# A change to a kernel

A Trainium2 kernel in raw Bass. Each change is traced through the code before it is run; then its result is given, and at the end why.

## The inputs

From the reference program:

~~~python
kernel_name = 'mk_decoder_preln_d2_seqx_r4_5e934d'
~~~

The reference program's inputs, by name, type and shape:

~~~text
x: float32 [8, 512, 256]
ctx_1024: float32 [8, 512, 256]
fside_BxSxS2_0: float32 [8, 512, 512]
mask_BxSxS2_ik1: int32 [8, 512, 512]
L0_attn_Wq: float32 [256, 256]
L0_attn_bq: float32 [256]
L0_attn_Wk: float32 [256, 256]
L0_attn_bk: float32 [256]
L0_attn_Wv: float32 [256, 256]
L0_attn_bv: float32 [256]
L0_attn_Wo: float32 [256, 256]
L0_attn_bo: float32 [256]
L0_xattn_w_q: float32 [256, 256]
L0_xattn_w_kv: float32 [512, 256]
L0_xattn_w_out: float32 [256, 256]
L0_xattn_b_out: float32 [256]
L0_ffn_w_gate: int32 [768, 256]
L0_ffn_w_up: int32 [768, 256]
L0_ffn_w_down: int32 [256, 768]
L1_attn_q_w: float32 [256, 256]
L1_attn_q_b: float32 [256]
L1_attn_kv_w: float32 [256, 512]
L1_attn_kv_b: float32 [512]
L1_attn_o_w: float32 [256, 256]
L1_attn_o_b: float32 [256]
L1_xattn_wq_k: float32 [256, 256]
L1_xattn_wq_b: float32 [256]
L1_xattn_wk_k: float32 [256, 256]
L1_xattn_wk_b: float32 [256]
L1_xattn_wv_k: float32 [256, 256]
L1_xattn_wv_b: float32 [256]
L1_xattn_wo_k: float32 [256, 256]
L1_xattn_wo_b: float32 [256]
L1_ffn_w1: float32 [1024, 256]
L1_ffn_w2: float32 [256, 1024]
~~~

## The kernel

This version passes the check below. Parts that the changes do not touch are left out, as marked.

~~~python
from contextlib import ExitStack
import numpy as np
import concourse.bass as bass
from concourse import mybir
from concourse.alu_op_type import AluOpType as ALU
ACT = mybir.ActivationFunctionType
AX = mybir.AxisListType
F32 = mybir.dt.float32
BF16 = mybir.dt.bfloat16
I32 = mybir.dt.int32
P = 128
B, S, D, H = 8, 512, 256, 16
DH = D // H
T = S // P
F = D // P
G = H // 4
# ... lines 17 to 19 left out
NPART = 6 * DH
R_POS = NPART
R_MAX = NPART + 2
K_MAX, K_ALL = NPART + 2, NPART + 5
Q_PARTS = (0, 0, 1, 1, 0, 2)
K_PARTS = (0, 1, 0, 1, 2, 0)
ISCALE = 1.0 / DH ** 0.5
NEG_CAUSAL = -float(2.0 ** 100)
NEG_MASK = 999292928.0 / ISCALE
MAGIC = 12582912.0
NW = 3
class Phase:
    def __init__(self, name, n, src, dst, causal=False, rope=False, cross=False, weighted=False):
        self.name, self.n, self.src, self.dst = name, n, src, dst
        self.causal, self.rope, self.cross, self.weighted = causal, rope, cross, weighted
        self.w = n % 2
    def q0(self, kt):
        return P * kt if self.causal else 0
    def keys(self, qt):
        return P * (qt + 1) if self.causal else S
# ... lines 40 to 90 stand in the diff
    def __init__(self, steps):
        self.n = {}
        total = {}
        for t, step in enumerate(steps):
            for item in order_of(step):
                kind = item[0]
                keys = [kind] + ["ring"] * (kind in RING_ITEMS)
                self.n[(t, item)] = {key: total.get(key, 0) for key in keys}
                for key in keys:
                    total[key] = total.get(key, 0) + 1
        self.total = total
    def ring(self, t, item):
        return self.n[(t, item)]["ring"]
    def count(self, t, item):
# ... lines 105 to 110 stand in the diff
            "probs_made values_made acc_saved inv_made neg1_made neg2_made neg3_made neg_made max_rows_in y_out "
            "mask_in0 mask_in1 mask_made g_in0 g_in1 g_in2 g_in3 pool_weighed dve_weighed slope_in").split()
    def __init__(self, nc, ctx, dram, group):
        self.nc, self.dram, self.group = nc, dram, group
        def sb(name, shape, dt):
# ... lines 116 to 125 left out
        self.tri_kq = sb("tri_kq", [P, P], BF16)
        self.diag = sb("diag", [P, P], BF16)
        self.qs = sb("qs", [P, 2, H, S], BF16)
        self.ks = sb("ks", [P, 2, H, S], BF16)
        self.v = sb("v", [P, 2, T, H, 32], F32)
        self.probs = sb("probs", [P, 2, 4, S], F32)
        self.xin = sb("xin", [P, T, D], F32)
# ... lines 133 to 158 left out
            self.diag2 = sb("diag2", [P, P], BF16)
            self.gT = sb("gT", [P, T, S], F32)
            self.maskT = sb("maskT", [P, 2, T, S], BF16)
# ... lines 162 to 167 left out
        self.sem = {name: ctx.enter_context(nc.semaphore(f"{name}_{group}")) for name in self.SEMS}
        self.setup_sem = [ctx.enter_context(nc.semaphore(f"setup{i}_{group}")) for i in range(3)]
    def setup(self, phases):
        nc, d, s = self.nc, self.dram, self.setup_sem
        loads, made, _ = s
        with nc.Block() as block:
            @block.sync
            def _(sp):
                n = 0
                def load(dst, src):
                    nonlocal n
                    sp.dma_start(dst, src).then_inc(loads, 16)
# ... lines 180 to 189 left out
                load(self.tri_kq[:], d["mats"][2])
                load(self.diag[:], d["mats"][3])
                if self.group == 0:
                    load(self.cos[:], d["rope"][0])
                    load(self.sin[:], d["rope"][1])
                else:
                    load(self.diag2[:], d["mats"][4])
                for par in range(2):
                    load(self.ks[R_POS:K_ALL, par, :, :], d["key_rows"])
                    load(self.qs[R_POS:R_MAX, par, :, :], d["slopes"][0])
                sp.wait_ge(loads, n)
            @block.vector
            def _(dve):
                nc.vector.memset(self.mhalf[:], -0.5).then_inc(made, 1)
                if self.group == 1:
                    nc.vector.memset(self.ones_right[:, 0:16], 0.0).then_inc(made, 1)
# ... lines 206 to 214 stand in the diff
        with nc.Block() as block:
            @block.sync
            def _(sp):
                self.sync_program(sp, steps, pl)
            @block.gpsimd
            def _(pool):
                self.pool_program(pool, steps, pl)
            @block.scalar
            def _(act):
                self.act_program(act, steps, pl)
            @block.vector
            def _(dve):
                self.dve_program(dve, steps, pl)
            @block.tensor
            def _(pe):
                self.pe_program(pe, steps, pl)
        self.clear(self.sem.values())
    def fill_wait(self, pe, k):
        if k >= NW:
            pe.wait_ge(self.sem[f"free{k % NW}"], k // NW)
    def filled_wait(self, eng, k):
        eng.wait_ge(self.sem["filled"], k + 1)
    def freed(self, ins, k):
        ins.then_inc(self.sem[f"free{k % NW}"], 1)
    def taken_wait(self, eng, pl, t, item):
        if pl.has(t, item):
            k = pl.ring(t, item)
            eng.wait_ge(self.sem[f"free{k % NW}"], k // NW + 1)
    def pe_past(self, eng, pl, t, item):
        if pl.has(t, item):
            eng.wait_ge(self.sem["filled"], pl.ring(t, item) + 1)
    def sync_program(self, sp, steps, pl):
        d, s = self.dram, self.sem
        news = [t for t, st in enumerate(steps) if st.new]
# ... lines 249 to 251 left out
        for t, st in enumerate(steps):
            if st.new:
                ph, b, par = st.new
                n = news.index(t)
                if n:
                    sp.wait_ge(s["xn_made"], n)
                    sp.wait_ge(s["xres_made"], n)
                sp.dma_start(self.xin[:], d[ph.src][b].rearrange("(t p) f -> p t f", p=P)).then_inc(s["x_in"], 16)
                if ph.cross:
                    self.pe_past(sp, pl, t - 1, ("v", 1))
                    sp.dma_start(self.ctxT[:], d["ctxT"][b].rearrange("(f p) c -> p f c", p=P)).then_inc(s["ctx_in"], 16)
                if self.group == 1:
                    if self.units_before(steps, t):
                        sp.wait_ge(s["values_made"], self.units_before(steps, t))
                    sp.dma_start(self.qs[R_POS:R_MAX, par, :, :], d["slopes"][1 if ph.n == 2 else 0]).then_inc(s["slope_in"], 16)
            if st.unit and st.unit[0].weighted and not (t and steps[t - 1].unit[0].weighted):
                for kt in range(T):
                    sp.dma_start(self.gT[:, kt, :], d["gT"][st.unit[1], kt * P:(kt + 1) * P, :]).then_inc(s[f"g_in{kt}"], 16)
                    g_n[kt] += 1
            for item in order_of(st):
                kind = item[0]
                if kind == "out" and item[1] == 1:
                    ph, b, par = st.tail
                    self.taken_wait(sp, pl, t, ("out", 1))
                    sp.dma_start(d[ph.dst][b].rearrange("(t p) f -> p t f", p=P), self.y[:]).then_inc(s["y_out"], 16)
                    y_n += 1
# ... lines 278 to 288 stand in the diff
                        sp.wait_ge(s["values_made"], self.units_before(steps, t))
                    stack = self.qs if x == "q" else self.ks
                    for j, part in enumerate(Q_PARTS if x == "q" else K_PARTS):
                        sp.dma_start(stack[DH * j:DH * j + DH, par, :, :],
                                     scr[part].rearrange("(h i) c -> i h c", i=DH)).then_inc(s[f"stack_{x}_in"], 16)
                elif kind == "mask":
                    ph, b, par = st.new
# ... lines 296 to 300 left out
                    src = (d["maskT"] if i < 4 else d["mask"])[b, (i % 4) * P:(i % 4 + 1) * P, :]
                    sp.dma_start(self.mask_raw[:, masks % 2, :], src).then_inc(s[f"mask_in{masks % 2}"], 16)
                    masks += 1
                elif kind == "negT":
                    ph, b, par = st.unit if item[1] == "unit" else st.new
                    n = pl.count(t, item)
                    self.taken_wait(sp, pl, t, item)
# ... lines 308 to 313 left out
                elif kind == "values" and st.unit[0].weighted and item[1] >= 12 and t + 1 < len(steps) \
                        and steps[t + 1].unit and steps[t + 1].unit[0].weighted:
                    kt = item[1] - 12
                    U = pl.count(t, ("weigh", item[1]))
                    sp.wait_ge(s["pool_weighed"], U + 1)
                    sp.wait_ge(s["dve_weighed"], U + 1)
                    sp.dma_start(self.gT[:, kt, :], d["gT"][steps[t + 1].unit[1], kt * P:(kt + 1) * P, :]).then_inc(s[f"g_in{kt}"], 16)
                    g_n[kt] += 1
        tot = pl.total
        if news:
            sp.wait_ge(s["x_in"], 16 * len(news))
# ... lines 325 to 327 left out
            sp.wait_ge(s["stack_q_in"], 96 * len(news))
            sp.wait_ge(s["stack_k_in"], 96 * len(news))
            if self.group == 1:
                sp.wait_ge(s["slope_in"], 16 * len(news))
        if tot.get("negT"):
            sp.wait_ge(s["max_rows_in"], 48 * tot["negT"])
        if y_n:
            sp.wait_ge(s["y_out"], 16 * y_n)
    def pool_program(self, pool, steps, pl):
        nc, s = self.nc, self.sem
        news = [t for t, st in enumerate(steps) if st.new]
        for t, st in enumerate(steps):
            for item in order_of(st):
                kind = item[0]
                if kind == "stats":
                    n = news.index(t)
                    pool.wait_ge(s["stats_made"], 2 * n + 2)
                    nc.gpsimd.tensor_scalar(self.veps[:], self.mv[:, :, 1], EPS, None, ALU.add).then_inc(s["eps_added"], 1)
                    pool.wait_ge(s["eps_added"], n + 1)
                    nc.gpsimd.tensor_tensor(self.rstd[:], self.veps[:], self.mhalf[:], ALU.pow).then_inc(s["rstd_made"], 1)
                elif kind == "xT" and item[1] == 1:
                    ph, b, par = st.new
                    if self.units_before(steps, t):
                        pool.wait_ge(s["values_made"], self.units_before(steps, t))
                    nc.gpsimd.memset(self.v[:, par, :, :, 16:32], 0.0 if ph.weighted else 1.0).then_inc(s["v_init"], 1)
# ... lines 353 to 367 left out
                elif kind == "res":
                    ph, b, par = st.new
                    self.taken_wait(pool, pl, t, ("out", 1))
# ... lines 371 to 373 left out
                elif kind == "weigh":
                    u = item[1]
                    U = pl.count(t, item)
                    kt = u % T
                    pool.wait_ge(s["probs_made"], 2 * (self.units_before(steps, t) + u) + 1)
                    pool.wait_ge(s[f"g_in{kt}"], 16 * self.g_loads(steps, t))
                    if U:
                        pool.wait_ge(s["values_made"], self.units_before(steps, t) + u)
                    nc.gpsimd.tensor_tensor(self.wprobs[:, 0:2, :], self.probs[:, u % 2, 0:2, :],
                                            self.gT[:, kt:kt + 1, :].broadcast_to([P, 2, S]), ALU.mult).then_inc(s["pool_weighed"], 1)
    def units_before(self, steps, t):
        return 16 * sum(bool(q.unit) for q in steps[:t])
    def g_loads(self, steps, t):
        return sum(bool(q.unit and q.unit[0].weighted) for q in steps[:t + 1])
    def act_program(self, act, steps, pl):
        nc, s = self.nc, self.sem
        masks = 0
        for t, st in enumerate(steps):
            for item in order_of(st):
# ... lines 393 to 407 stand in the diff
                    g = item[1]
                    self.pe_past(act, pl, t, ("gather", g - 1, "unit") if g else ("gather", G - 1, "tail"))
                    nc.scalar.activation(self.o_sum[:], self.acc[:], ACT.Copy).then_inc(s["acc_saved"], 1)
                elif kind == "turn":
                    k = pl.ring(t, item)
                    self.filled_wait(act, k)
                    self.pe_past(act, pl, t - 1, ("out", 1))
                    self.freed(nc.scalar.activation(self.oT[:, item[1], :], self.w[k % NW][:], ACT.Copy), k)
                elif kind == "xT":
                    k = pl.ring(t, item)
                    self.filled_wait(act, k)
                    self.pe_past(act, pl, t - 1, ("v", 1))
                    self.freed(nc.scalar.activation(self.xnT[:, item[1], :], self.w[k % NW][:], ACT.Copy), k)
                elif kind in ("q", "k"):
                    ph, b, par = st.new
                    k = pl.ring(t, item)
                    self.filled_wait(act, k)
                    if pl.has(t - 1, ("cast2", kind)):
                        act.wait_ge(s["part_made"], 2 * pl.count(t - 1, ("cast2", kind)) + 2)
# ... lines 427 to 429 left out
                elif kind == "cast1":
# ... lines 431 to 437 left out
                    else:
                        self.taken_wait(act, pl, t, (x, 0))
                        self.taken_wait(act, pl, t, (x, 1))
# ... lines 441 to 445 left out
                elif kind == "mask":
# ... lines 447 to 450 left out
                    if i == 0 and self.units_before(steps, t):
                        act.wait_ge(s["values_made"], self.units_before(steps, t))
# ... lines 453 to 468 left out
    def dve_program(self, dve, steps, pl):
        nc, s = self.nc, self.sem
        news = [t for t, st in enumerate(steps) if st.new]
        for t, st in enumerate(steps):
            for item in order_of(st):
                kind = item[0]
                if kind == "stats":
                    n = news.index(t)
                    dve.wait_ge(s["x_in"], 16 * (n + 1))
                    for qt in range(T):
                        ins = nc.vector.bn_stats(self.bn[:, qt, :], self.xin[:, qt, :])
                    ins.then_inc(s["stats_made"], 1)
                    dve.wait_ge(s["stats_made"], 2 * n + 1)
                    for qt in range(T):
                        ins = nc.vector.bn_aggr(self.mv[:, qt, :], self.bn[:, qt, :])
                    ins.then_inc(s["stats_made"], 1)
                elif kind == "norm":
                    n = news.index(t)
                    dve.wait_ge(s["rstd_made"], n + 1)
# ... lines 488 to 493 left out
                    ins.then_inc(s["xn_made"], 1)
                elif kind == "rope":
                    n = pl.count(t, item)
                    x = self.f32[item[1]]
                    self.taken_wait(dve, pl, t, (item[1], 0))
                    self.taken_wait(dve, pl, t, (item[1], 1))
# ... lines 500 to 507 left out
                elif kind == "v":
# ... lines 509 to 511 left out
                    if self.units_before(steps, t) and item[1] == 0:
                        dve.wait_ge(s["values_made"], self.units_before(steps, t))
                    r = item[1]
                    self.freed(nc.vector.tensor_tensor(
                        self.v[:, par, 2 * r:2 * r + 2, :, 0:DH],
                        self.w[k % NW][:].rearrange("p (t h i) -> p t h i", t=2, i=DH),
                        self.bias_v[:, ph.w:ph.w + 1, :].rearrange("p a (h i) -> p a h i", i=DH).broadcast_to([P, 2, H, DH]),
                        ALU.add), k)
                elif kind == "max":
                    _, who, h, qt = item
                    ph, b, par = st.unit if who == "unit" else st.new
                    k = pl.ring(t, item)
                    bank = self.w[k % NW]
                    place = (h // 4) % 2
                    self.filled_wait(dve, k)
                    if ph.weighted:
                        if who == "new":
                            dve.wait_ge(s["mask_made"], 8 * self.masked(steps, t))
                        ins = nc.vector.tensor_tensor_reduce(bank[:], bank[:], self.mneg[:, par, qt, :], 1.0, -3.0e38,
                                                             ALU.add, ALU.max, self.mx[:, place, qt, h % 4:h % 4 + 1])
                    else:
                        ins = nc.vector.tensor_reduce(self.mx[:, place, qt, h % 4:h % 4 + 1], bank[:, 0:ph.keys(qt)],
                                                      AX.X, ALU.max)
                    self.freed(ins, k)
# ... lines 536 to 545 stand in the diff
                    nc.vector.tensor_scalar(self.mp[:, pc, :, 0, :], self.mx[:, pc], -1.0, None, ALU.mult).then_inc(s["neg1_made"], 1)
                    dve.wait_ge(s["neg1_made"], n + 1)
                    nc.vector.scalar_tensor_tensor(out=self.mr[:, pc], in0=self.mx[:, pc], scalar=-1.0, in1=self.mp[:, pc, :, 0, :],
                                                   op0=ALU.mult, op1=ALU.subtract).then_inc(s["neg2_made"], 1)
                    dve.wait_ge(s["neg2_made"], n + 1)
# ... lines 551 to 554 left out
                elif kind == "gather":
                    g = item[1]
                    k = pl.ring(t, item)
                    n = pl.count(t, item)
                    bank = self.w[k % NW][:].rearrange("p (t h i) -> p t h i", t=T, i=32)
                    self.filled_wait(dve, k)
                    if n:
                        pk = self.gather_rings(pl)[n - 1]
                        dve.wait_ge(s[f"free{pk % NW}"], pk // NW + 1)
# ... lines 564 to 567 left out
                    self.freed(nc.vector.tensor_tensor(
                        self.o_norm[:, :, 64 * g:64 * g + 64].rearrange("p t (h i) -> p t h i", i=DH),
                        bank[:, :, :, 0:DH], self.inv[:, :, :, None].broadcast_to([P, T, 4, DH]), ALU.mult), k)
                elif kind == "out":
                    ph, b, par = st.tail
# ... lines 573 to 580 stand in the diff
                elif kind == "weigh":
                    u = item[1]
                    U = pl.count(t, item)
                    kt = u % T
                    dve.wait_ge(s["probs_made"], 2 * (self.units_before(steps, t) + u) + 2)
                    dve.wait_ge(s[f"g_in{kt}"], 16 * self.g_loads(steps, t))
                    if U:
                        dve.wait_ge(s["values_made"], self.units_before(steps, t) + u)
                    nc.vector.tensor_tensor(self.wprobs[:, 2:4, :], self.probs[:, u % 2, 2:4, :],
                                            self.gT[:, kt:kt + 1, :].broadcast_to([P, 2, S]), ALU.mult).then_inc(s["dve_weighed"], 1)
    def gather_rings(self, pl):
        return sorted(pl.ring(t, it) for (t, it) in pl.n if it[0] == "gather")
    def masked(self, steps, t):
        return sum(bool(q.new and q.new[0].weighted) for q in steps[:t + 1])
    def pe_program(self, pe, steps, pl):
        nc, s = self.nc, self.sem
        news = [t for t, st in enumerate(steps) if st.new]
        mm = nc.tensor.matmul
        for t, st in enumerate(steps):
            for item in order_of(st):
                kind = item[0]
                if kind in RING_ITEMS:
                    k = pl.ring(t, item)
# ... lines 604 to 632 stand in the diff
                    U = pl.count(t, item)
                    g, kt = u // T, u % T
                    q0 = ph.q0(kt)
                    pe.wait_ge(s["probs_made"], 2 * U + 2)
                    if u == 0:
                        self.taken_wait(pe, pl, t - 1, ("v", 0))
                        self.taken_wait(pe, pl, t - 1, ("v", 1))
                        if t and steps[t - 1].new:
                            pe.wait_ge(s["v_init"], news.index(t - 1) + 1)
                    if kt == 0 and U >= 4:
                        pe.wait_ge(s["acc_saved"], U // T)
                    if ph.weighted:
                        n = pl.count(t, ("weigh", u))
                        pe.wait_ge(s["pool_weighed"], n + 1)
                        pe.wait_ge(s["dve_weighed"], n + 1)
                    for hh in range(4):
                        out = self.acc[32 * hh:32 * hh + 32, q0:S]
# ... lines 650 to 657 left out
                    ins.then_inc(s["values_made"], 1)
                elif kind == "gather":
                    g, who = item[1], item[2]
                    if who == "unit" or t:
                        at = (t, ("save", g)) if who == "unit" else (t - 1, ("save", g))
                        if pl.has(*at):
                            pe.wait_ge(s["acc_saved"], pl.count(*at) + 1)
# ... lines 665 to 667 left out
                    ins.then_inc(s["filled"], 1)
                elif kind == "turn":
                    if item[1] == 0:
                        self.taken_wait(pe, pl, t, ("gather", G - 1, "tail"))
# ... lines 672 to 675 left out
                    ins.then_inc(s["filled"], 1)
                elif kind == "out":
                    ph = st.tail[0]
                    if item[1] == 0:
                        self.taken_wait(pe, pl, t, ("turn", 0))
                        self.taken_wait(pe, pl, t, ("turn", 1))
# ... lines 682 to 687 left out
                    ins.then_inc(s["filled"], 1)
                elif kind == "xT":
                    pe.wait_ge(s["xn_made"], news.index(t) + 1)
# ... lines 691 to 694 left out
                    ins.then_inc(s["filled"], 1)
                elif kind in ("q", "k", "v"):
                    ph = st.new[0]
                    m = "qkv".index(kind)
                    src = self.ctxT if ph.cross and kind != "q" else self.xnT
                    if kind == "q" and item[1] == 0:
                        self.taken_wait(pe, pl, t, ("xT", 0))
                        self.taken_wait(pe, pl, t, ("xT", 1))
                    if kind == "k" and item[1] == 0 and ph.cross:
                        pe.wait_ge(s["ctx_in"], 16 * sum(steps[i].new[0].cross for i in news if i <= t))
                    self.fill_wait(pe, k)
                    if kind == "v":
                        for j in range(2):
                            kt = 2 * item[1] + j
# ... lines 709 to 716 left out
                    ins.then_inc(s["filled"], 1)
                elif kind == "max":
                    _, who, h, qt = item
# ... lines 720 to 732 left out
                    ins.then_inc(s["filled"], 1)
                elif kind == "negT":
                    pe.wait_ge(s["neg_made"], pl.count(t, ("neg",) + item[1:]) + 1)
                    self.fill_wait(pe, k)
                    half = bank[0:12, 0:S // 2].bitcast(BF16)
# ... lines 738 to 740 left out
                    ins.then_inc(s["filled"], 1)
    def run(self, phases):
# ... lines 743 to 745 left out
        def at(i):
            return (seq[i][0], seq[i][1], i % 2) if 0 <= i < len(seq) else None
        def pair(i):
            self.block([Step(at(i + e - 2), at(i + e - 1), at(i + e)) for e in range(2)])
        for n, ph in enumerate(phases):
# ... lines 751 to 755 left out
FFN_NW = 8
def ffn_order(front, main, main_items):
# ... lines 758 to 760 left out
        for i, item in enumerate(front):
            spread[min(i, len(main_items)) if main else 0].append(item)
    items = []
    for i, item in enumerate(main_items if main else []):
        items += spread[i] + [item]
        spread[i] = []
    for rest in spread:
        items += rest
    return items
class Ffn:
    def __init__(self, nc, ctx, dram, tag, src, dst, sems):
        self.nc, self.ctx, self.dram, self.tag, self.src, self.dst = nc, ctx, dram, tag, src, dst
        self.ident = self.sb("ident", [P, P], F32)
        self.ident_b = self.sb("ident_b", [P, P], BF16)
        self.xin = self.sb("xin", [P, 2, T, D], F32)
        self.xn = self.sb("xn", [P, T, D], F32)
        self.y = self.sb("y", [P, T, D], F32)
        self.bn = self.sb("bn", [P, T, 6], F32)
        self.mv = self.sb("mv", [P, T, 2], F32)
        self.veps = self.sb("veps", [P, T], F32)
        self.mhalf = self.sb("mhalf", [P, T], F32)
        self.rstd = self.sb("rstd", [P, T], F32)
        self.w = [ctx.enter_context(nc.psum_tensor(f"bank{i}_{tag}", [P, S], F32)) for i in range(FFN_NW)]
        names = "x_in stats_made rstd_made eps_added xn_made filled y_out".split() + [f"free{i}" for i in range(FFN_NW)] + sems
        self.sem = {n: ctx.enter_context(nc.semaphore(f"{n}_{tag}")) for n in names}
# ... lines 786 to 794 stand in the diff
            for item in items:
                ring = item[0] in self.RING
                self.n[(t, item)] = (total.get(item[0], 0), total.get("ring", 0))
                total[item[0]] = total.get(item[0], 0) + 1
                total["ring"] = total.get("ring", 0) + ring
        self.total = total
    def count(self, t, item):
        return self.n[(t, item)][0]
    def ring(self, t, item):
        return self.n[(t, item)][1]
    def fill_wait(self, pe, k):
        if k >= FFN_NW:
            pe.wait_ge(self.sem[f"free{k % FFN_NW}"], k // FFN_NW)
    def freed(self, ins, k):
        ins.then_inc(self.sem[f"free{k % FFN_NW}"], 1)
    def filled_wait(self, eng, k):
        eng.wait_ge(self.sem["filled"], k + 1)
    def taken_wait(self, eng, t, item):
        if (t, item) in self.n:
            k = self.ring(t, item)
            eng.wait_ge(self.sem[f"free{k % FFN_NW}"], k // FFN_NW + 1)
    def pe_past(self, eng, t, item):
        if (t, item) in self.n:
            eng.wait_ge(self.sem["filled"], self.ring(t, item) + 1)
    def block(self, steps):
        nc = self.nc
        orders = [ffn_order(self.FRONT if f else [], m, self.MAIN) for f, m in steps]
        self.place(orders)
        self.fronts = [t for t, st in enumerate(steps) if st[0]]
        with nc.Block() as block:
            @block.sync
            def _(sp):
                self.sync_program(sp, steps, orders)
            @block.gpsimd
            def _(pool):
                self.pool_program(pool, steps, orders)
            @block.scalar
            def _(act):
                self.act_program(act, steps, orders)
            @block.vector
            def _(dve):
                self.dve_program(dve, steps, orders)
            @block.tensor
            def _(pe):
                self.pe_program(pe, steps, orders)
# ... lines 840 to 849 stand in the diff
        for t, (front, main) in enumerate(steps):
            if front:
                b, par = front
                if t and steps[t - 1][1]:
                    self.taken_wait(sp, t - 1, self.LAST)
                sp.dma_start(self.xin[:, par], d[self.src][b].rearrange("(t p) f -> p t f", p=P)).then_inc(s["x_in"], 16)
                nf += 1
            if main:
                self.taken_wait(sp, t, self.LAST)
                sp.dma_start(d[self.dst][main[0]].rearrange("(t p) f -> p t f", p=P), self.y[:]).then_inc(s["y_out"], 16)
                ny += 1
        if nf:
            sp.wait_ge(s["x_in"], 16 * nf)
        if ny:
            sp.wait_ge(s["y_out"], 16 * ny)
    def pool_rstd(self, pool, t):
        nc, s = self.nc, self.sem
        n = self.fronts.index(t)
        pool.wait_ge(s["stats_made"], 2 * n + 2)
        nc.gpsimd.tensor_scalar(self.veps[:], self.mv[:, :, 1], EPS, None, ALU.add).then_inc(s["eps_added"], 1)
        pool.wait_ge(s["eps_added"], n + 1)
        nc.gpsimd.tensor_tensor(self.rstd[:], self.veps[:], self.mhalf[:], ALU.pow).then_inc(s["rstd_made"], 1)
    def dve_stats(self, dve, t, par):
        nc, s = self.nc, self.sem
        n = self.fronts.index(t)
        dve.wait_ge(s["x_in"], 16 * (n + 1))
        for qt in range(T):
            ins = nc.vector.bn_stats(self.bn[:, qt, :], self.xin[:, par, qt, :])
        ins.then_inc(s["stats_made"], 1)
        dve.wait_ge(s["stats_made"], 2 * n + 1)
        for qt in range(T):
            ins = nc.vector.bn_aggr(self.mv[:, qt, :], self.bn[:, qt, :])
        ins.then_inc(s["stats_made"], 1)
    def dve_norm(self, dve, t, par):
        nc, s = self.nc, self.sem
        n = self.fronts.index(t)
        dve.wait_ge(s["rstd_made"], n + 1)
        for qt in range(T):
            ins = nc.vector.tensor_scalar(self.xn[:, qt, :], self.xin[:, par, qt, :], self.mv[:, qt, 0:1],
                                          self.rstd[:, qt:qt + 1], ALU.subtract, ALU.mult)
        ins.then_inc(s["xn_made"], 1)
class GatedFfn(Ffn):
    SCALE = 1.0 / 127.0
    RING = ("xT", "gate", "up", "down")
    FRONT = [("stats",), ("norm",), ("xT", 0), ("xT", 1), ("part", 0), ("part", 1)]
# ... lines 895 to 910 left out
    def setup(self):
        nc, d = self.nc, self.dram
        loads, made = self.setup_sem
        with nc.Block() as block:
            @block.sync
            def _(sp):
# ... lines 917 to 922 left out
            def _(dve):
# ... lines 924 to 928 left out
            def _(act):
# ... lines 930 to 934 left out
        for t, items in enumerate(orders):
# ... lines 936 to 944 left out
    def act_program(self, act, steps, orders):
        nc, s = self.nc, self.sem
        for t, items in enumerate(orders):
            for item in items:
# ... lines 949 to 956 left out
                elif kind == "part":
                    n = self.fronts.index(t)
                    par = steps[t][0][1]
                    if item[1] == 0:
                        self.taken_wait(act, t, ("xT", 0))
                        self.taken_wait(act, t, ("xT", 1))
# ... lines 963 to 966 left out
                elif kind == "gate":
                    n = self.count(t, item)
                    self.filled_wait(act, k)
                    if n >= 2:
                        pt, pitem = self.nth("up", n - 2)
                        self.taken_wait(act, pt, pitem)
                    self.freed(nc.scalar.activation(self.silu[:, n % 2, :], self.w[k % FFN_NW][:], ACT.Silu, scale=self.SCALE), k)
    def nth(self, kind, n):
        return next(key for key, (c, _) in self.n.items() if key[1][0] == kind and c == n)
    def dve_program(self, dve, steps, orders):
        nc, s = self.nc, self.sem
        for t, items in enumerate(orders):
            for item in items:
                kind = item[0]
                k = self.ring(t, item)
                if kind == "stats":
                    self.dve_stats(dve, t, steps[t][0][1])
                elif kind == "norm":
                    self.pe_past(dve, t - 1, ("xT", 1))
                    self.dve_norm(dve, t, steps[t][0][1])
                elif kind == "up":
                    n = self.count(t, item)
                    self.filled_wait(dve, k)
                    self.taken_wait(dve, t, ("gate", item[1]))
                    if item[1] == 0:
                        self.pe_past(dve, t - 1, ("down", 1))
                    self.freed(nc.vector.scalar_tensor_tensor(out=self.hT[:, item[1], :], in0=self.w[k % FFN_NW][:], scalar=self.SCALE,
                                                              in1=self.silu[:, n % 2, :], op0=ALU.mult, op1=ALU.mult), k)
                elif kind == "down":
# ... lines 996 to 1003 stand in the diff
    def pe_program(self, pe, steps, orders):
        nc, s = self.nc, self.sem
        mm = nc.tensor.matmul
        for t, items in enumerate(orders):
            for item in items:
# ... lines 1009 to 1011 left out
                k = self.ring(t, item)
                bank = self.w[k % FFN_NW]
                if kind == "xT":
                    pe.wait_ge(s["xn_made"], self.fronts.index(t) + 1)
# ... lines 1016 to 1018 left out
                elif kind in ("gate", "up"):
                    if t and item == ("gate", 0):
                        pe.wait_ge(s["part_made"], 2 * (self.fronts.index(t - 1) + 1))
# ... lines 1022 to 1028 left out
                elif kind == "down":
                    if item[1] == 0:
                        for h in range(NH0):
                            self.taken_wait(pe, t, ("up", h))
# ... lines 1033 to 1038 left out
                ins.then_inc(s["filled"], 1)
class TernaryFfn(Ffn):
    RING = ("xT", "hid", "hT", "out")
# ... lines 1042 to 1071 left out
    def setup(self):
# ... lines 1073 to 1075 left out
        with nc.Block() as block:
            @block.sync
            def _(sp):
# ... lines 1079 to 1083 left out
            def _(pe):
# ... lines 1085 to 1087 left out
            def _(dve):
# ... lines 1089 to 1110 left out
        for t, items in enumerate(orders):
# ... lines 1112 to 1114 left out
    def act_program(self, act, steps, orders):
        nc, s = self.nc, self.sem
        for t, items in enumerate(orders):
            for item in items:
# ... lines 1119 to 1125 left out
                elif kind == "hid":
                    par = steps[t][1][1]
                    qt, half = item[1:]
# ... lines 1129 to 1132 left out
                    self.freed(nc.scalar.activation(self.h[:, n % 2, half * S:(half + 1) * S], self.w[k % FFN_NW][:], ACT.Gelu,
                                                    scale=self.xback[:, par, qt:qt + 1]), k)
# ... lines 1135 to 1142 left out
        return next(key for key, (c, _) in self.n.items() if key[1][0] == kind and c == n)
    def dve_program(self, dve, steps, orders):
        nc, s = self.nc, self.sem
        for t, items in enumerate(orders):
            for item in items:
# ... lines 1148 to 1153 left out
                elif kind == "xmax":
                    n = self.fronts.index(t)
                    par = steps[t][0][1]
                    dve.wait_ge(s["xn_made"], n + 1)
# ... lines 1158 to 1162 left out
                    if t and steps[t - 1][1]:
                        self.taken_wait(dve, t - 1, ("hid", T - 1, 1))
# ... lines 1165 to 1176 left out
                elif kind == "hmax":
# ... lines 1178 to 1181 left out
                    self.taken_wait(dve, t, ("hid", qt, 0))
                    self.taken_wait(dve, t, ("hid", qt, 1))
                    if n >= 2:
                        pt, pitem = self.nth("out", n - 2)
                        self.taken_wait(dve, pt, pitem)
# ... lines 1187 to 1198 left out
                        pt, pitem = self.nth("hT", n - 2)
                        self.pe_past(dve, pt, pitem)
                    nc.vector.tensor_scalar(self.hq[:, pc], self.h[:, pc], MAGIC, 127.0, ALU.subtract, ALU.min).then_inc(s["hq_made"], 1)
                elif kind == "out":
                    par = steps[t][1][1]
# ... lines 1204 to 1211 stand in the diff
        nc, s = self.nc, self.sem
        mm = nc.tensor.matmul
        for t, items in enumerate(orders):
            for item in items:
# ... lines 1216 to 1218 left out
                k = self.ring(t, item)
                bank = self.w[k % FFN_NW]
                if kind == "xT":
                    pe.wait_ge(s["xq_made"], self.fronts.index(t) + 1)
                    self.fill_wait(pe, k)
                    half = bank[:, 0:S // 2].bitcast(BF16)
                    for qt in range(T):
                        ins = nc.tensor.transpose(half[:, qt * P:(qt + 1) * P], self.xq[:, qt, item[1] * P:(item[1] + 1) * P], self.ident_b[:])
                elif kind == "hid":
                    qt, half = item[1:]
                    par = steps[t][1][1]
                    if qt == 0 and half == 0:
                        self.taken_wait(pe, t - 1, ("xT", 0))
                        self.taken_wait(pe, t - 1, ("xT", 1))
# ... lines 1233 to 1243 left out
                elif kind == "out":
                    n = self.count(t, item)
                    self.taken_wait(pe, t, ("hT", item[1]))
# ... lines 1247 to 1249 left out
                ins.then_inc(s["filled"], 1)
# ... lines 1251 to 1317 left out
~~~

## The check

Each version is built for the chip and then run in the instruction-level simulator with its race detector on. The run must end, and the outputs must be finite and agree with the reference within bounds. A version can fail by a data race, a semaphore race, a deadlock, NaN or inf, wrong values, a read of memory that it has not written, or a refusal by the build. The simulator fills memory that was never written with NaN and refuses most reads of bytes that still belong to an earlier tile. The race detector takes semaphore waits and drains, with what follows from them, as order. Queue order serves between TensorE's matmuls and transposes, except in the row-tile case below; on another engine it does not order a compute instruction's write after an earlier compute instruction's read, whatever the distance. It also counts as data races, when nothing orders them, two engines on one PSUM bank and 32-partition quadrant, reads included; two matmuls from different row tiles of one tiling mode into one bank and quadrant; and two Pool instructions in which different Q7 cores both read or both write the same 16 partitions, the cores being counted from each operand's start partition. A wait on an engine's compute instruction covers its earlier compute instructions. Most reads of SBUF or PSUM bytes last written under another tensor's name are refused, padding included.

## Change 1, to the kernel above

~~~diff
--- before.py
+++ after.py
@@ -40,51 +40,63 @@
 class Step:
     def __init__(self, tail, unit, new):
         self.tail, self.unit, self.new = tail, unit, new
+EARLY_HEADS = 6
+SLOTS = G * T
+def max_items(who, h):
+    return [("max", who, h, qt) for qt in range(T)]
 def order_of(step):
-    side = [[] for _ in range(17)]
+    side = [[] for _ in range(SLOTS + 1)]
+    maxima = [[] for _ in range(SLOTS)]
+    if step.unit:
+        for h in range(EARLY_HEADS, H):
+            maxima[h - EARLY_HEADS] = max_items("unit", h)
+            if h % 4 == 3:
+                side[h - EARLY_HEADS + 1] += [("neg", "unit", h // 4), ("negT", "unit", h // 4)]
+        for g in range(G - 1):
+            side[T * g + 5] += [("gather", g, "unit")]
     if step.tail:
         side[0] += [("gather", G - 1, "tail")]
         side[1] += [("turn", 0), ("turn", 1)]
         side[2] += [("out", 0), ("out", 1)]
-    if step.unit:
-        for g in (2, 3):
-            for i in range(4):
-                side[4 * (g - 2) + i] += [("max", "unit", 4 * g + h, i) for h in range(4)]
-            side[4 * (g - 2) + 4] += [("neg", "unit", g)]
-            side[4 * (g - 2) + 4] += [("negT", "unit", g)]
-        for g in range(G - 1):
-            side[4 * g + 5] += [("gather", g, "unit")]
     if step.new:
         ph = step.new[0]
-        side[0] = [("stats",)] + side[0]
-        side[0] += [("norm",)]
+        rope = {x: [("rope", x)] * ph.rope for x in "qk"}
+        side[0] = [("stats",)] + side[0] + [("norm",)]
         side[1] += [("xT", 0), ("xT", 1)]
-        side[2] += [("q", 0), ("q", 1)]
-        side[3] += [("res",)]
-        side[3] += [("rope", "q")] * ph.rope + [("cast1", "q"), ("k", 0), ("k", 1)]
-        side[4] += [("rope", "k")] * ph.rope + [("cast2", "q")]
-        side[5] += [("v", 0), ("cast1", "k")]
-        side[6] += [("v", 1), ("cast2", "k")]
+        if ph.cross:
+            side[1] += [("k", 0), ("k", 1)]
+            side[2] += [("cast1", "k"), ("q", 0), ("q", 1)]
+            side[3] += [("cast2", "k"), ("cast1", "q")]
+            side[4] += [("cast2", "q")]
+        else:
+            side[2] += [("q", 0), ("q", 1)]
+            side[3] += rope["q"] + [("cast1", "q"), ("k", 0), ("k", 1)]
+            side[4] += [("cast2", "q")] + rope["k"] + [("cast1", "k")]
+            side[5] += [("cast2", "k")]
+        side[6] += [("res",), ("v", 0)]
+        side[7] += [("v", 1)]
         if ph.weighted:
-            for i in range(4):
-                side[3 + i] += [("mask", i), ("mask", 4 + i)]
-        for g in (0, 1):
-            for i in range(4):
-                side[8 + 4 * g + i] += [("max", "new", 4 * g + h, i) for h in range(4)]
-            side[12 + 4 * g] += [("neg", "new", g), ("negT", "new", g)]
+            for i in range(T):
+                side[4 + i] += [("mask", i), ("mask", T + i)]
+        for h in range(EARLY_HEADS):
+            maxima[SLOTS - EARLY_HEADS + h] = max_items("new", h)
+            if h % 4 == 3:
+                side[SLOTS - EARLY_HEADS + h + 1] += [("neg", "new", h // 4), ("negT", "new", h // 4)]
     items = []
-    for u in range(17):
-        if step.unit and u < 16:
-            items.append(("scores", u))
-        items += side[u] if u < 16 else []
+    for u in range(SLOTS + 1):
+        m = maxima[u] if u < SLOTS else []
+        if step.unit and u < SLOTS:
+            items += [("scores", u, 0)] + m[:1] + [("scores", u, 1)] + m[1:2]
+        else:
+            items += m[:2]
+        items += side[u] + m[2:3]
         if step.unit and u >= 1:
             if step.unit[0].weighted:
                 items.append(("weigh", u - 1))
             items.append(("values", u - 1))
             if (u - 1) % T == T - 1:
                 items.append(("save", (u - 1) // T))
-        if u == 16:
-            items += side[16]
+        items += m[3:]
     return items
 RING_ITEMS = ("gather", "turn", "out", "max", "negT", "xT", "q", "k", "v")
 class Places:
@@ -105,6 +117,11 @@
         return self.n[(t, item)][item[0]]
     def has(self, t, item):
         return (t, item) in self.n
+def clear_all(nc, sems):
+    numbers = sorted(s.num for s in sems)
+    assert numbers == list(range(numbers[0], numbers[0] + len(numbers)))
+    nc.sync.sem_clear(range(numbers[0], numbers[-1] + 1))
+    nc.all_engine_barrier()
 class Attention:
     SEMS = ("x_in ctx_in stats_made rstd_made eps_added xn_made xres_made v_init filled free0 free1 free2 "
             "rope_turned rope_sin rope_cos rope_made cast_made part_made parts_out stack_q_in stack_k_in scores_made "
@@ -206,9 +223,7 @@
                     nc.vector.memset(self.ones_right[:, 16:32], 1.0).then_inc(made, 1)
         self.clear(s)
     def clear(self, sems):
-        for s in sems:
-            self.nc.sync.sem_clear(s)
-        self.nc.all_engine_barrier()
+        clear_all(self.nc, sems)
     def block(self, steps):
         nc = self.nc
         pl = Places(steps)
@@ -278,11 +293,11 @@
                 elif kind == "cast2":
                     ph, b, par = st.new
                     x = item[1]
-                    n = 2 * news.index(t) + (x == "k")
+                    n = pl.count(t, item)
                     sp.wait_ge(s["part_made"], 2 * n + 2)
                     scr = d[f"scr_{x}"]
-                    if n >= 2:
-                        sp.wait_ge(s[f"stack_{x}_in"], 96 * (n // 2))
+                    if news.index(t):
+                        sp.wait_ge(s[f"stack_{x}_in"], 96 * news.index(t))
                     sp.dma_start(scr.rearrange("a (f p) c -> p a f c", p=P), self.parts[:]).then_inc(s["parts_out"], 16)
                     sp.wait_ge(s["parts_out"], 16 * (n + 1))
                     if self.units_before(steps, t):
@@ -393,15 +408,14 @@
                 kind = item[0]
                 if kind == "scores":
                     ph, b, par = st.unit
-                    u = item[1]
-                    U = pl.count(t, item)
+                    _, u, half = item
+                    U = pl.count(t, item) // 2
                     q0 = ph.q0(u % T)
-                    for half in range(2):
-                        act.wait_ge(s["scores_made"], 2 * U + half + 1)
-                        if U >= 2:
-                            act.wait_ge(s["values_made"], U - 1)
-                        nc.scalar.activation(self.probs[:, u % 2, 2 * half:2 * half + 2, q0:S], self.e[half][:, :, q0:S],
-                                             ACT.Exp, scale=ISCALE).then_inc(s["probs_made"], 1)
+                    act.wait_ge(s["scores_made"], 2 * U + half + 1)
+                    if U >= 2:
+                        act.wait_ge(s["values_made"], U - 1)
+                    nc.scalar.activation(self.probs[:, u % 2, 2 * half:2 * half + 2, q0:S], self.e[half][:, :, q0:S],
+                                         ACT.Exp, scale=ISCALE).then_inc(s["probs_made"], 1)
                 elif kind == "save":
                     n = pl.count(t, item)
                     act.wait_ge(s["values_made"], pl.count(t, ("values", 4 * item[1] + 3)) + 1)
@@ -536,10 +550,8 @@
                 elif kind == "neg":
                     _, who, g = item
                     n = pl.count(t, item)
-                    last = pl.ring(t, ("max", who, 4 * g + 3, 3))
-                    for i in range(3):
-                        k = last - i
-                        dve.wait_ge(s[f"free{k % NW}"], k // NW + 1)
+                    for qt in range(T):
+                        self.taken_wait(dve, pl, t, ("max", who, 4 * g + 3, qt))
                     pc = g % 2
                     if n >= 2:
                         dve.wait_ge(s["max_rows_in"], 48 * (n - 1))
@@ -573,8 +585,9 @@
                     r = item[1]
                     k = pl.ring(t, item)
                     self.filled_wait(dve, k)
-                    if t and r == 0 and steps[t - 1].tail:
-                        dve.wait_ge(s["y_out"], 16)
+                    before = sum(bool(q.tail) for q in steps[:t])
+                    if before and r == 0:
+                        dve.wait_ge(s["y_out"], 16 * before)
                     self.freed(nc.vector.tensor_tensor(
                         self.y[:, 2 * r:2 * r + 2, :], self.w[k % NW][:].rearrange("p (t f) -> p t f", t=2),
                         self.xres[:, par, 2 * r:2 * r + 2, :], ALU.add), k)
@@ -604,29 +617,28 @@
                     bank = self.w[k % NW]
                 if kind == "scores":
                     ph, b, par = st.unit
-                    u = item[1]
-                    U = pl.count(t, item)
+                    _, u, half = item
+                    U = pl.count(t, item) // 2
                     g, kt = u // T, u % T
                     q0 = ph.q0(kt)
-                    at = (t - 1, ("negT", "new", g)) if g < 2 else (t, ("negT", "unit", g))
+                    at = (t - 1, ("negT", "new", g)) if 4 * g + 3 < EARLY_HEADS else (t, ("negT", "unit", g))
                     if kt == 0 and pl.has(*at):
                         pe.wait_ge(s["max_rows_in"], 48 * (pl.count(*at) + 1))
                     if u == 0 and ph.weighted and t and self.masked(steps, t - 1):
                         pe.wait_ge(s["mask_made"], 8 * self.masked(steps, t - 1))
-                    for half in range(2):
-                        if U:
-                            pe.wait_ge(s["probs_made"], 2 * (U - 1) + half + 1)
-                        for hh in range(2):
-                            h = 4 * g + 2 * half + hh
-                            out = self.e[half][:, hh, :]
-                            more = ph.weighted or ph.causal
-                            ins = mm(out[:, q0:S], self.ks[0:K_ALL, par, h, kt * P:(kt + 1) * P],
-                                     self.qs[0:K_ALL, par, h, q0:S], start=True, stop=not more)
-                            if ph.causal:
-                                ins = mm(out[:, q0:q0 + P], self.diag[:], self.tri_kq[:], start=False, stop=True)
-                            if ph.weighted:
-                                ins = mm(out, self.diag2[:], self.maskT[:, par, kt, :], start=False, stop=True)
-                        ins.then_inc(s["scores_made"], 1)
+                    if U:
+                        pe.wait_ge(s["probs_made"], 2 * (U - 1) + half + 1)
+                    for hh in range(2):
+                        h = 4 * g + 2 * half + hh
+                        out = self.e[half][:, hh, :]
+                        more = ph.weighted or ph.causal
+                        ins = mm(out[:, q0:S], self.ks[0:K_ALL, par, h, kt * P:(kt + 1) * P],
+                                 self.qs[0:K_ALL, par, h, q0:S], start=True, stop=not more)
+                        if ph.causal:
+                            ins = mm(out[:, q0:q0 + P], self.diag[:], self.tri_kq[:], start=False, stop=True)
+                        if ph.weighted:
+                            ins = mm(out, self.diag2[:], self.maskT[:, par, kt, :], start=False, stop=True)
+                    ins.then_inc(s["scores_made"], 1)
                 elif kind == "values":
                     ph, b, par = st.unit
                     u = item[1]
@@ -786,9 +798,7 @@
     def sb(self, name, shape, dt):
         return self.ctx.enter_context(self.nc.sbuf_tensor(f"{name}_{self.tag}", shape, dt))
     def clear(self, sems):
-        for s in sems:
-            self.nc.sync.sem_clear(s)
-        self.nc.all_engine_barrier()
+        clear_all(self.nc, sems)
     def place(self, orders):
         self.n, total = {}, {}
         for t, items in enumerate(orders):
@@ -840,10 +850,9 @@
         self.clear(self.sem.values())
     def run(self):
         self.setup()
-        self.block([((0, 0), None)])
-        with self.nc.Fori(0, B // 2 - 1) as j:
-            self.block([((2 * j + e + 1, 1 - e), (2 * j + e, e)) for e in range(2)])
-        self.block([((B - 1, 1), (B - 2, 0)), (None, (B - 1, 1))])
+        def at(i):
+            return (i, i % 2) if 0 <= i < B else None
+        self.block([(at(i), at(i - 1)) for i in range(B + 1)])
     def sync_program(self, sp, steps, orders):
         d, s = self.dram, self.sem
         nf = ny = 0
@@ -996,8 +1005,9 @@
                     par = steps[t][1][1]
                     r = item[1]
                     self.filled_wait(dve, k)
-                    if t and r == 0 and steps[t - 1][1]:
-                        dve.wait_ge(s["y_out"], 16)
+                    before = sum(bool(m) for _, m in steps[:t])
+                    if before and r == 0:
+                        dve.wait_ge(s["y_out"], 16 * before)
                     self.freed(nc.vector.scalar_tensor_tensor(out=self.y[:, 2 * r:2 * r + 2, :], in0=self.w[k % FFN_NW][:].rearrange("p (t f) -> p t f", t=2),
                                                               scalar=self.SCALE, in1=self.xin[:, par, 2 * r:2 * r + 2, :],
                                                               op0=ALU.mult, op1=ALU.add), k)
@@ -1204,8 +1214,9 @@
                     qt = item[1]
                     n = self.count(t, item)
                     self.filled_wait(dve, k)
-                    if t and qt == 0 and steps[t - 1][1]:
-                        dve.wait_ge(s["y_out"], 16)
+                    before = sum(bool(m) for _, m in steps[:t])
+                    if before and qt == 0:
+                        dve.wait_ge(s["y_out"], 16 * before)
                     self.freed(nc.vector.scalar_tensor_tensor(out=self.y[:, qt, :], in0=self.w[k % FFN_NW][:, 0:D], scalar=self.hst[:, n % 2, 4:5],
                                                               in1=self.xin[:, par, qt, :], op0=ALU.mult, op1=ALU.add), k)
     def pe_program(self, pe, steps, orders):
~~~

### Trace

1. The hunks, in order.
 - `order_of`: scores split into halves `("scores", u, half)`; maxima per head at slots, EARLY_HEADS = 6; q/k/v, res and mask placements move; cross phases take k before q.
 - `clear_all`: one range `sem_clear` in place of a loop.
 - sync `cast2`: n becomes `pl.count`, and the `stack_{x}_in` wait uses `news.index(t)`.
 - ACT scores: one half per item, U = count // 2.
 - DVE `neg`: waits on four max items through `taken_wait`.
 - DVE `out` and both FFN outs: `y_out` wait of 16 * before.
 - PE scores: halves, and the `max_rows_in` test by EARLY_HEADS.
 - FFN `run`: one unrolled block of nine steps.

2. Head coverage. "unit" heads 6..15 sit at maxima[0..9]; "new" heads 0..5 at maxima[10..15]. h=7 gives neg/negT group 1 "unit" at side[2]; h=11 gives group 2 at side[6]; h=15 gives group 3 at side[10]. "new" h=3 gives group 0 at side[14]. Scores of group 1 begin at u=4, group 2 at u=8, group 3 at u=12, each later than its negT (side 2, 6, 10). PE waits: `4 * g + 3 < EARLY_HEADS` holds only for g=0 (3<6), so g=0 uses (t-1, negT new 0), and g=1 uses (t, negT unit 1) as 7<6 fails. This matches the placement.

3. Does group 1 keep its statistics when it spans two steps? Heads 4 and 5 are written to `mx[:, 1, qt, 0:2]` in step t-1, heads 6 and 7 in step t. Place is (h//4)%2. Between them, maxima at slots 14, 15 (h=4, 5) and then slots 0, 1 (h=6, 7) touch place 1 alone. Across blocks mx persists in SBUF, and the block end orders it. Reuse: "new" h=0 at slot 10 writes place 0, last read by neg of group 2 at side[6]; "new" h=4 at slot 14 writes place 1 after neg of group 3 at side[10]. All of those are DVE instructions. Is the write after the earlier read ordered? `neg` ends with a chain of waits, `dve.wait_ge(s["neg2_made"], n + 1)`, which covers the mx reads of neg1 and neg2.

4. `neg` waits: the old form waited on the last three rings; items were consecutive then. Now the four items of head 4g+3 may be apart in the ring. Each of the four is waited on with `free{k%NW} >= k//NW + 1`. A wait on an engine's compute instruction covers its earlier compute instructions, and DVE frees the max items in order, so the earlier heads of the group in the same block are covered. Do free counts mix engines? Bank k%NW is refilled by PE only after `free >= k//NW`, so increments to one free semaphore are sequential. For "unit" group 1 with heads 4 and 5 made in a prior step of the same block, the DVE order also covers them.

5. Do max items of head 7 precede neg in the item list? Head 7 is maxima[1]: m[:1] after scores half 0, m[1:2] after half 1, then side[1] and m[2:3], then values, then m[3:] at the end of slot 1. neg is at side[2], after all of these. Head 11 at slot 5, neg at 6. Head 15 at slot 9, neg at 10. Head "new" 3 at slot 13, neg at 14. All earlier. `Places` and the engine loops use order_of for every engine, so all orders agree.

6. At the "new" early heads: max needs stacked q and k. cast2 k sits at side[5] or, in cross phases, side[3]; q cast2 at side[4]. New maxima start at slot 10. PE's max code lies partly in lines left out (720-732), which hold the waits for `stack_q_in` / `stack_k_in`. Values of those waits depend on totals, 96 per new, with six DMAs of 16: 6*16 = 96, unaffected by x order.

7. `cast2` count: `pl.count(t, ("cast2", x))` counts by kind "cast2" over both x, in item order. Non-cross: q then k, 2*idx and 2*idx+1 as before. Cross: k first takes the even n. `part_made >= 2n+2`: Pool raises part_made in `cast1` and `cast2` (lines partly unseen); in program order cast1 k then cast1 q for cross. Each cast presumably increments in item order. parts_out: 16*(n+1), in order of issue, with a wait after each, so one in flight. Scratch reuse: scr_x of the previous new was read by stack_x DMAs; wait 96*news.index(t) covers all earlier x stacks. Old: n=2 gives 96, the same. Correct.

8. Is cast1 guarded against cast2 sharing `parts`? Cross order: cast1 k (side 2), cast2 k and cast1 q (side 3), cast2 q (side 4). cast1 q must wait for the DMA of parts from cast2 k. Line 431-445 are left out; their waits matter. In the old order for non-cross: cast1 q (3), cast2 q (4), cast1 k (5), cast2 k (6). New non-cross: cast2 q, rope k, cast1 k at side 4. If the hidden wait used `2*news.index + (x=="k")` as its count rather than `pl.count`, a cross phase would be off: for x="k" first, n=1 would demand parts_out 16 before any. The hidden lines are untouched by the diff; whether they count by item cannot be read. The diff's author changed the sync side only, which fits hidden lines that use `pl.count(t, item)`, as the neighbouring `pl.count(t - 1, ("cast2", kind))` does.

9. That neighbour: ACT `q`/`k`: `if pl.has(t - 1, ("cast2", kind)): part_made >= 2 * count(t-1, ("cast2", kind)) + 2`. It counts by item, so it stays right with k before q: in a cross step k has count 0 of that step and waits 2, the moment cast2 k finished.

10. Semaphore deadlock in the ring for cross: side[1] is turn 0, turn 1, xT 0, xT 1, k 0, k 1. PE `k`: "if kind == 'k' and item[1]==0 and ph.cross: wait ctx_in". q waits taken xT. ctxT load: the sync queue at step t waits `xn_made >= n`, `xres_made >= n`, then `pe_past(t-1, ("v",1))`, all previous-step events. `res` moved to side[6]: xres_made of the previous step still completes in that step. `sync` for step t starts with these loads before its later items of t, no cycle. Does sync block in step t-1 on something of step t? Its items end with the out, cast2, mask, negT and values of t-1; none waits on t.

11. `res` at side[6] on Pool: it waits `taken_wait(("out", 1))` for xres of the tail, out being at side[2], earlier. xres write after norm reads xin; xin stays until `xres_made`. res reads xin until then. x_in for the next step waits on xres_made. Closed. Pool order: weigh items now lie before res; weigh waits on probs, values and g_in. values u is after weigh u-1 in the list; PE is independent of res until the next xin. No cycle.

12. Mask placement: slots 4..7 with `mask_in{masks % 2}`; the mask pair (i, 4+i) order is the same sequence, one slot later. maskT for par of the new step is used at the next step. mneg is read at max "new" from slot 10, after slot 7. But "unit" maxima heads 6..15 read `mneg[:, par]` of the unit's parity through slot 9 while mask writes the new parity; par alternates, since `at(i)` gives i % 2. Line 450ff: `i == 0` waits values_made of units_before, hence the prior unit's maxima? mneg of the new parity was read by the unit two steps before, heads up to 15; in step t-1 the unit's scores finished, after max_rows_in of its group 3, which follows all its maxima. values_made at 16 per unit covers. Fine.

13. DVE max: `if who == "new": wait mask_made >= 8*masked`. For "unit" heads in the first step of a block, mask came in an earlier block or step. In the same block the DVE already waited in t-1 at "new".

14. qs rows: negT DMA writes the qs max rows via `max_rows_in` 48 per negT. Now group 1's rows are written at "unit" time in step t to qs[par] for heads 4..7, after max heads 6, 7 on PE read qs. Max matmuls use rows up to R_MAX or so; K_MAX = NPART+2 excludes the max rows (NPART+2..4). No overlap. Count of negT per step: group 0 "new", groups 1-3 "unit". In a block's first step, count for "unit" 1 starts at 0 and the `has` test for g=0 at t=0 fails, as the earlier block finished; block end waits `48 * tot["negT"]`. Sequence in t: unit1 (n), unit2, unit3, new0; next t: g=0 waits count+1 of new0. DMAs of different negT may be in flight together under one semaphore: 48*(c+1) could be met by others' increments? `neg` with n >= 2 waits `max_rows_in >= 48 * (n-1)`. Two negT in flight: slots 2 and 6 are far apart, but on sync issue negT 1 could follow while negT 0 is incomplete only if nothing waits. PE at u=4 waits 48*(count+1) before scores of group 1; is negT 2 issued before that? negT unit 2 on PE follows scores 4 in PE order and so follows that wait. For new0 (side 14): PE passed u=12's wait on unit 3. Next unit1 (t+1, side 2): PE passed u=0's wait on new0. Every negT is preceded by a wait on the one before. When the step has no unit (first step), new0 is alone in it.

15. In a step with no unit and no new follow-on: tail-only steps have no negT. pipeline: block pairs of (i-2+e, ...). Step with new but no unit: next step has the unit. Good. `maxima` "new" in a step with step.new only. `if not unit: items += m[:2]`. Good.

16. pool ring at slot 16: side[16] is appended before values 15, since `items += side[u] + m[2:3]` precedes values. Old code put side[16] after values 15 and save. What is now in side[16]? "new" h=5: 5%4=1, none; unit gather: T*g+5 = 5, 9, 13. So side[16] is empty. side[14] holds neg new 0.

17. gather unit g at side 5, 9, 13: save g happens at u = 4g+4, before. For u=4: values 3, then save 0; gather 0 at side[5]. Good. ACT save waits pe_past gather g-1: gather 0 at side 5 before save 1 at u=8. Good.

18. Scores on PE: half loop. Half 1 of scores u now comes after a max fill that needs ring bank freed by DVE. DVE processes max in the same order; DVE before may hold weigh u-2, which waits `probs_made 2*(u-2)+2`, earlier. ACT order: scores u half 0, then half 1, interleaved with ring items by position. Every dependency points to an earlier item of the list, or the same one. values u-1 on PE waits probs_made 2U+2 from scores half 1 of u-1, earlier. Count U//2: t's second step with offset 32; half 0 gives even count, half 1 odd; //2 equal. probs WAR: `values_made >= U-1`, as before. Weighted: probs of u read by weigh, whose wprobs go to values u. Closed.

19. PE position waits `kt == 0 and pl.has(*at)` run twice; harmless. For half 1 the `e[half]` wait is 2*(U-1)+half+1, as before.

20. Sync order: cast2 on sync blocks on part_made and stack waits `values_made >= units_before`; v at DVE waits the same. Sync at side[2] handles negT unit 1 before cast2 at side 3/4. "out" at side 2: order in side[2] starts with neg/negT unit 1 (the unit block now comes first), then out. DVE neg before out. DVE `y_out` wait 16*before: y DMA of an earlier step was issued earlier in sync's order. y_out max is two steps per block here: before=1 gives 16. Same. sync `taken_wait` out.

21. side[0]: `[("stats",)] + side[0] + [("norm",)]`; side[0] may hold gather tail. With unit, is anything in side[0]? h=6 adds none. Good. Cross side[1] k uses ctxT while ring order k before q: PE's `q` item 0 waits on xT taken; non-cross k follows q still. Cross k does not read xnT; v in cross reads ctxT. xT at ACT waits pe_past(t-1, v 1); but q of step t-1 reads xnT, earlier than v. Good. In cross, ctxT load waits on v 1 of t-1. Closed. rope in cross: `rope` omitted; if a phase were both, it would be lost; phases are drawn in left-out lines, while the name suggests rope for self attention only.

22. DVE rope then cast: order in side[4] is cast2 q, rope k, cast1 k; rope k waits taken k 0, k 1 (side 3). Rope's own counts by item. cast1 k on ACT needs parts free: waits parts_out for cast2 q, placed before it in side 4. In cross, cast2 k precedes cast1 q in side 3. Single parts buffer satisfied.

23. `clear_all`: `assert numbers == list(range(...))` needs contiguous numbers. Attention `self.sem` and `setup_sem` are allocated in one comprehension each. Ffn `self.sem` likewise from `names` in one comprehension; Ffn setup_sem is in left-out lines. ExitStack entries never release between, so sequential numbering is plausible. `self.setup_sem` in `loads, made` form. Range clear on `sem_clear` accepts a range is builder behaviour; a range that covers exactly the same set changes nothing else.

24. FFN unrolled: nine steps, i=0..8, `(at(i), at(i-1))`: step 8 is (None, (7,1)). sync: xin[par] load waits taken LAST of t-1 when steps[t-1] had main: step t loads parity t%2, whose last reader is main t-2 in step t-1. Good. y: before = number of mains so far; step 2 waits 16, step 8 waits 112. y_out DMAs are one at a time. stats: x_in 16*(n+1): is the load of step t+1 in flight with step t's? sync's step-t main waits taken LAST of t before t+1's load, after stats of t. In step 0 (no main), step 1's load issues with no wait: x_in for loads 0 and 1 both in flight, and DVE waits `x_in >= 16` for load 0. Increments of load 1 could help to meet 16. Was this so before? The first block held a single step with one load; the loop block had load e=0, and t=1 waited LAST of t=0. So this overlap is new.

25. Does step 1's guard close it? `if t and steps[t - 1][1]: taken_wait`. steps[0][1] is None, so no wait at t=1. SP sequence: dma xin[:,0] then_inc x_in 16; no main at t=0; dma xin[:,1] then_inc x_in 16. DVE `dve_stats(t=0)` waits 16. The DMA page of the Trainium skill states that each participating engine posts a +1 and two in-flight DMAs sharing one semaphore can satisfy the wait before the first has landed. So a wait for 16 can be met by increments from two unordered DMAs on the SP queue. This is a semaphore race if the detector does not take one queue's DMAs as ordered. 

26. Does the passing code do this elsewhere? In attention, stack_q DMAs put six of 16 on one semaphore but wait for the whole 96. setup loads wait for n, the total. `g_in{kt}` and `mask_in{masks % 2}` have separate semaphores per slot, a sign that the kernel's author avoids partial waits on shared semaphores. x_in in attention waits xn_made between loads. max_rows_in was shown serialised in step 14. So the kernel is careful everywhere except here; the intermediate wait of 16 with 32 possible is met only in the FFN step 0/1.

27. Is anything in left-out lines able to close it? The FFN sync_program is printed from its head (`d, s`, `nf = ny = 0`) through the loop with no gap. Nothing stands between the two loads. The fault holds for both FFN classes if both use `Ffn.run` and its sync_program.

28. Weighing. Attention's reordering closes at each point traced, with hidden cast1 and max lines among the open parts. The FFN block's two x_in loads, unordered under one semaphore with a wait at 16, is certain in the program text on every schedule. The forecast is a semaphore race; as a data race on xin it would be the same fault seen second.

Verdict before the run: it fails with a semaphore race (chance of passing: 15 in 100).

### Result

The version failed with a semaphore race.

~~~text
SemaphoreRace: DVE (I-8170) waits for semaphore $145 x_in_gated >= 16, which can be met by SP (I-7833) (incremented it to 16) and also by SP (I-7834) (incremented it to 32): on hardware the wait may pass after either.
~~~

## Trying a fix

Steps 24 and 25 found this: SP I-7833 and I-7834 are the loads of FFN steps 0 and 1, raising $145 x_in_gated to 16 and 32, while DVE I-8170 waits for 16. SP must wait for earlier loads before issuing another; the shared sync_program also mends TernaryFfn.

~~~diff
--- before.py
+++ after.py
@@ -862,4 +862,6 @@
                 if t and steps[t - 1][1]:
                     self.taken_wait(sp, t - 1, self.LAST)
+                if nf:
+                    sp.wait_ge(s["x_in"], 16 * nf)
                 sp.dma_start(self.xin[:, par], d[self.src][b].rearrange("(t p) f -> p t f", p=P)).then_inc(s["x_in"], 16)
                 nf += 1
~~~

At step 1 nf is 1, so SP waits for 16 before its second load; that load's increments then follow all those DVE counts. Later loads behave alike, and a load never waits on itself, so no deadlock arises. stats_made covers the reuse of mv between steps 0 and 1. The remaining risk is a hidden fault: left-out guards conditioned on a preceding main, or the hidden cast1 counts in attention. Chance of passing: 83 in 100.

The patched version passed the check.

The pass confirms that the wait before each load cures the fault; the patched version was not run on a chip. It gives up the overlap of the first two loads; for later loads the wait is already met. "SP must wait for earlier loads" is too strong: one semaphore for each half of `xin` would serve as well, with no wait between the first two loads. That `TernaryFfn` shares the patched `sync_program` is likely, since some of its lines are left out.

## Why change 1 failed

The deciding rule is in the message and in the Trainium skill's DMA page: two DMAs in flight on one semaphore can fill the count early. Before the change the first load had a block to itself, closed by `16 * nf`; each loop block began on cleared semaphores, and its second load followed `taken_wait` on `LAST`. A chip could give `bn_stats` unlanded bytes; not run here.

The trace in hindsight. The forecast was right, and by the real cause; steps 24 and 25 decided it. Step 12 has one slip: the last unit that read `mneg` of the new parity is that of step t-1, not that of two steps before; the `values_made` wait it names covers that read. Steps 6, 7 to 9, 12 and 22 rested partly on left-out lines, and step 23 partly on a guess that semaphore numbers are contiguous. The patched version keeps the new item order and `clear_all` and passes, which settles those doubts for the simulator only. Step 27's reach to both FFN classes is likely; the message names only the gated one. The trace named no second fault, and the run showed none.

To carry over. When blocks are merged into one, check whether two DMA loads can now be in flight on one semaphore while a consumer waits for only the first load's count; here a first step without its main part left out the wait that keeps the later loads apart.
